# Convolution, feed-forward, spectral mixing and fp8 feed-forward over 56x56 images

A Trainium2 kernel in raw Bass, and a series of changes to it. Each change is traced through the code, then its result is given.

`conv_phase` turns images eight at a time into tokens, applies banded matrices built from the filters, and stores the tokens in `h_dram`. `make_weights` then prepares the weights, and `image_phase` runs turns 0 to `NB`, in which the first half of image n is interleaved with the second half of image n - 1. All engines walk the same stage order over 7 token chunks (`NC`) and 8 spectral chunks (`ND`), with two slots for most chunk buffers and PSUM banks split into a ring of five for ScalarE and three for VectorE. In the turns each hand-over shown is a `Signal` that counts increments per image. Signals of the second half, which starts one turn later, are credited one image at the start, so that turn n can await `n * per + k + 1`.

## The inputs

The reference program's inputs, by name, type and shape:

~~~text
x: float32 [32, 96, 56, 56]
L0_conv_conv_w: float32 [96, 1, 7, 7]
L0_conv_conv_b: float32 [96]
L0_conv_ln_g: float32 [96]
L0_conv_ln_b: float32 [96]
L0_conv_w1: float32 [96, 384]
L0_conv_b1: float32 [384]
L0_conv_w2: float32 [384, 96]
L0_conv_b2: float32 [96]
L0_conv_layer_scale: float32 [96, 1, 1]
L1_attn_w1: float32 [192, 96]
L1_attn_bn1_gamma: float32 [192]
L1_attn_bn1_beta: float32 [192]
L1_attn_bn1_mean: float32 [192]
L1_attn_bn1_var: float32 [192]
L1_attn_r: float32 [192, 192]
L1_attn_i: float32 [192, 192]
L1_attn_rb: float32 [192]
L1_attn_ib: float32 [192]
L1_attn_w2: float32 [96, 192]
L1_attn_bn2_gamma: float32 [96]
L1_attn_bn2_beta: float32 [96]
L1_attn_bn2_mean: float32 [96]
L1_attn_bn2_var: float32 [96]
L1_ffn_W1: float32 [384, 96]
L1_ffn_b1: float32 [384]
L1_ffn_W2: float32 [96, 384]
L1_ffn_b2: float32 [96]
~~~

## The kernel

This version passes the check below. Parts that the changes do not touch are left out, as marked.

~~~python
from contextlib import ExitStack
import concourse.bass as bass
from concourse import mybir
F32 = mybir.dt.float32
F16 = mybir.dt.float16
F8 = mybir.dt.float8e5
ALU = mybir.AluOpType
ACT = mybir.ActivationFunctionType
C = 96
H2 = 192
FF = 384
SIDE = 56
NTOK = SIDE * SIDE
PT = 112
NQ = NTOK // PT
CH = 4
NC = NQ // CH
CW = CH * PT
K1 = PT // 2 + 1
NS = (K1 + 1) // 2
ND = (NS + CH - 1) // CH
NG = 8
NSLOT = NQ + 3
WROW = 1000
WW = SIDE * 9
WCH = 4
WRING = 4
LN0_EPS, LN_EPS, BN_EPS = 1e-5, 1e-5, 1e-5
def chunk_pairs(d):
    return min(CH, NS - CH * d)
class Signal:
    def __init__(self, ctx, nc, name, per, unit=1, lag=0):
        self.sem = ctx.enter_context(nc.semaphore(name))
        self.per, self.unit, self.lag = per, unit, lag
    def credit(self, eng):
        eng.sem_inc(self.sem, self.per * self.unit)
    def wait(self, eng, n, k=None):
        k = self.per - 1 if k is None else k
        value = (n + self.lag) * (self.per * self.unit) + (k + 1) * self.unit
        if isinstance(value, int) and value <= 0:
            return
        eng.wait_ge(self.sem, value)
    def wait_alone(self, eng, n, k, passed):
        self.wait(eng, n, k)
        eng.sem_inc(passed, 1)
def before(n, k, per, ring):
    if k >= ring:
        return n, k - ring
    return n - 1, max(j for j in range(per) if j % ring == k % ring)
def stages(p1, p23, ln0):
    order = []
    if p1:
        order += [("HT", c) for c in range(NC)]
    first3 = 6 if p1 else 5
    for k in range(first3 + NC + 2):
# ... lines 56 to 59 left out
        j = k - first3
        if p23 and 2 * k < ND:
            order.append(("B", 2 * k))
        if p23 and 0 <= j < NC:
# ... lines 64 to 66 left out
        if p23 and 0 <= j - 1 < NC:
            order.append(("F1", j - 1))
        if p23 and 2 * k < ND:
            order += [("C", 2 * k), ("B", 2 * k + 1)]
        if p1 and 0 <= k - 1 < NC:
            order.append(("N", k - 1))
        if p23 and 0 <= j < NC:
            order.append(("N2", j))
        if p23 and 2 * k < ND:
            order += [("W", 2 * k), ("C", 2 * k + 1)]
        if p1 and 0 <= k - 1 < NC:
# ... lines 78 to 95 left out
JOBS = {"M1": [("act", 3)], "B": [("dve", 2)], "M2": [("dve", 1)], "W": [("act", 1)], "IB": [("dve", 1)],
        "T": [("act", 1)], "W1": [("act", 2)], "A": [("act", 2)], "AP": [("dve", 1)], "T2": [("act", 1)],
        "F1": [("act", 3)], "F2": [("act", 1), ("dve", 1)]}
RING = {"act": 5, "dve": 3}
FIRST_BANK = {"act": 0, "dve": 5}
def banks(order, earlier):
    def uses(stages_):
        found, count = [], {"act": 0, "dve": 0}
        for name, c in stages_:
            jobs = [("act" if c % 2 == 0 else "dve", 1)] if name == "HT" else JOBS.get(name, [])
            for ring, n in jobs:
                for m in range(n):
                    found.append(((name, c, ring, m), FIRST_BANK[ring] + count[ring] % RING[ring]))
                    count[ring] += 1
        return found
# ... lines 111 to 116 left out
def hybrid_layers(nc: bass.Bass, x, filters, conv_b, ln_g, ln_b, w1, b1, w2, b2, layer_scale,
                  aw1, bn1, r, i_, rb, ib, aw2, bn2, fw1, fb1, fw2, fb2,
                  ident_c, fa_c, fb_c, ib_c, ia_c, out):
    NB = x.shape[0]
    h_dram = nc.dram_tensor("h_tokens", (NB, PT, NQ, C), F32, kind="Internal").ap()
    g_dram = nc.dram_tensor("outer_spectrum", (2 * K1, NQ, H2), F32, kind="Internal").ap()
    v_dram = nc.dram_tensor("inner_inverse", (PT, NS, C), F32, kind="Internal").ap()
    x_img = x.rearrange("b c h w -> b c (h w)")
    out_img = out.rearrange("b c h w -> b c (h w)")
    conv_phase(nc, x_img, filters, conv_b, ident_c, h_dram)
    image_phase(nc, x_img, h_dram, g_dram, v_dram, ln_g, ln_b, w1, b1, w2, b2, layer_scale, aw1, bn1, r, i_,
                rb, ib, aw2, bn2, fw1, fb1, fw2, fb2, ident_c, fa_c, fb_c, ib_c, ia_c, out_img)
def conv_phase(nc, x_img, filters, conv_b, ident_c, h_dram):
    NGROUP = x_img.shape[0] // NG
    SLOTS_T = 5
    NTB = (NQ + 1 + SLOTS_T - 1) // SLOTS_T
    NLOAD = C // WCH
    NROUND = NLOAD // WRING
    with ExitStack() as ctx:
        def sb(name, shape, dt=F32):
            return ctx.enter_context(nc.sbuf_tensor(name, shape, dt))
# ... lines 138 to 143 left out
        psum = ctx.enter_context(nc.psum_tensor("c_psum", [128, 8, 512], F32))
        consts_loaded = ctx.enter_context(nc.semaphore("c_consts_loaded"))
        pads_zeroed = ctx.enter_context(nc.semaphore("c_pads_zeroed"))
# ... lines 147 to 156 left out
        def _(sp):
            for b in range(NG):
                h_stored[b].credit(sp)
            sp.dma_start(ident[:, :], ident_c).then_inc(consts_loaded, 16)
            sp.dma_start(bias[:, :], bass.AP(conv_b.tensor, 0, [[0, PT], [1, C]])).then_inc(consts_loaded, 16)
            sp.wait_ge(pads_zeroed, 2)
            with sp.Fori(0, NGROUP) as g:
                for b in range(NG):
                    m = before(g, b, NG, 2)
                    turned.wait(sp, m[0], m[1] * NTB + NTB - 1)
                    sp.dma_start(xpad[:, b % 2, SIDE:SIDE + NTOK],
                                 x_img[bass.ds(g * NG + b, 1), :, :].rearrange("o c t -> (o c) t")).then_inc(x_loaded[b % 2].sem, 16)
                h_ready.wait(sp, g)
                for b in range(NG):
                    sp.dma_start(h_dram[bass.ds(g * NG + b, 1), :, :, :].rearrange("o p q c -> (o p) q c"),
                                 xt[:, b, 1:1 + NQ, :]).then_inc(h_stored[b].sem, 16)
            for b in range(NG):
                h_stored[b].wait(sp, NGROUP - 1)
        @block.gpsimd
        def _(pool):
            nc.gpsimd.memset(xpad[:, :, 0:SIDE], 0.0)
            nc.gpsimd.memset(xpad[:, :, SIDE + NTOK:], 0.0).then_inc(pads_zeroed, 1)
            nc.gpsimd.memset(xt[:, :, 0:1, :], 0.0)
            nc.gpsimd.memset(xt[:, :, NSLOT - 1:NSLOT, :], 0.0).then_inc(pads_zeroed, 1)
        @block.scalar
        def _(act):
            def load_filters(n):
                for row in range(2):
                    src = bass.AP(filters.tensor, n * (WCH * WROW) + row, [[9, SIDE], [WROW, WCH], [1, WW]])
                    act.dma_start(wt[row * SIDE:(row + 1) * SIDE, n % WRING, :, :], src).then_inc(filter_loaded[n % WRING].sem, 16)
            filter_ready.credit(act)
            with act.Fori(0, NGROUP) as g:
                filter_ready.wait(act, g - 1)
                for n in range(WRING):
                    load_filters(n)
                for b in range(NG):
                    for j in range(NTB):
                        k = b * NTB + j
                        turned.wait(act, g, k)
                        if j == 0:
                            h_stored[b].wait(act, g - 1)
                        w = min(SLOTS_T, NQ + 1 - SLOTS_T * j)
                        nc.scalar.copy(xt[:, b, 1 + SLOTS_T * j:1 + SLOTS_T * j + w, :],
                                       psum[0:PT, k % 4, 0:w * C].rearrange("p (s c) -> p s c", c=C)
                                       ).then_inc(turned_out.sem, 1)
                for n in range(NLOAD):
                    filter_loaded[n % WRING].wait(act, g, n // WRING)
                    m = before(g, n, NLOAD, 2)
                    summed.wait(act, m[0], (m[1] + 1) * WCH // 2 - 1)
                    nc.scalar.copy(toeplitz[:, n % 2, :, :].rearrange("p c (e x) -> p c e x", e=8),
                                   wt[:, n % WRING, :, :].rearrange("p c (x e) -> p c e x", e=9)[:, :, 0:8, :]
                                   ).then_inc(filter_ready.sem, 1)
                    if n + WRING < NLOAD:
                        filter_ready.wait(act, g, n)
                        load_filters(n + WRING)
        @block.tensor
        def _(pe):
            turned.credit(pe)
            summed.credit(pe)
            pe.wait_ge(consts_loaded, 32)
            pe.wait_ge(pads_zeroed, 2)
            with pe.Fori(0, NGROUP) as g:
                for b in range(NG):
                    x_loaded[b % 2].wait(pe, g, b // 2)
                    for j in range(NTB):
                        k = b * NTB + j
                        if k >= 4:
                            turned_out.wait(pe, g, k - 4)
                        for s in range(min(SLOTS_T, NQ + 1 - SLOTS_T * j)):
                            at = (SLOTS_T * j + s) * PT
                            pair = xpad[:, b % 2, at:at + PT]
                            last = pe.transpose(psum[0:PT, k % 4, s * C:(s + 1) * C], pair, ident[0:C, 0:C])
                        last.then_inc(turned.sem, 1)
                turned_out.wait(pe, g)
                for n in range(NLOAD):
                    filter_ready.wait(pe, g, n)
                    for half in range(WCH // 2):
                        k = n * WCH // 2 + half
                        if k >= 4:
                            h_ready.wait(pe, g, k - 4)
                        for cc in range(2):
                            ch = half * 2 + cc
                            for d in range(4):
                                last = pe.matmul(psum[0:PT, 4 + k % 4, cc * 224:(cc + 1) * 224],
                                                 toeplitz[:, n % 2, ch, 2 * d * SIDE:(2 * d + 2) * SIDE],
                                                 xt[:, :, d:d + NQ, WCH * n + ch],
                                                 start=(d == 0), stop=(d == 3))
                        last.then_inc(summed.sem, 1)
                h_ready.wait(pe, g)
        @block.vector
        def _(dve):
            dve.wait_ge(consts_loaded, 32)
            with dve.Fori(0, NGROUP) as g:
                for k in range(C // 2):
                    summed.wait(dve, g, k)
                    nc.vector.tensor_tensor(
                        xt[:, :, 1:1 + NQ, 2 * k:2 * k + 2].rearrange("p b q c -> p c b q"),
                        psum[0:PT, 4 + k % 4, 0:2 * NG * NQ].rearrange("p (c b q) -> p c b q", c=2, b=NG),
                        bias[:, 2 * k:2 * k + 2].unsqueeze(2).unsqueeze(3).to_broadcast([PT, 2, NG, NQ]),
                        ALU.add).then_inc(h_ready.sem, 1)
def image_phase(nc, x_img, h_dram, g_dram, v_dram, ln_g, ln_b, w1, b1, w2, b2, layer_scale, aw1, bn1, r, i_,
                rb, ib, aw2, bn2, fw1, fb1, fw2, fb2, ident_c, fa_c, fb_c, ib_c, ia_c, out_img):
    NB = x_img.shape[0]
    KF = FF // 128
    with ExitStack() as ctx:
        def sb(name, shape, dt=F32):
            return ctx.enter_context(nc.sbuf_tensor(name, shape, dt))
        def signal(name, per, unit=1):
            return Signal(ctx, nc, name, per, unit)
# ... lines 266 to 277 left out
        spec = sb("spec", [C, 2, 6])
        fw1_q = sb("fw1_q", [C, FF], F8)
        fw2_q = sb("fw2_q", [128, KF, C], F8)
        fb1_q = sb("fb1_q", [128, KF])
        fb2_q = sb("fb2_q", [C, 1])
        minus_half = sb("minus_half", [PT, NQ])
        x_sb = sb("x_sb", [C + 1, NTOK])
        xnt = sb("xnt", [C + 1, 2, CW])
        inner = sb("inner", [PT, NS, H2])
        back = sb("back", [2 * K1 + 1, NQ, C])
        make_weights(nc, ident, outer_dft, inner_dft, inner_inv, outer_inv, ln_gb, w1_sb, b1_sb, w2_sb, skip,
                     aw1_sb, aw2_sb, spec, fw1_q, fw2_q, fb1_q, fb2_q, minus_half, x_sb, xnt, inner, back,
                     ln_g, ln_b, w1, b1, w2, b2, layer_scale, aw1, bn1, r, i_, rb, ib, aw2, bn2, fw1, fb1,
                     fw2, fb2, ident_c, fa_c, fb_c, ib_c, ia_c)
        h = sb("h", [PT, NQ, C])
        hn = sb("hn", [C, NTOK])
        hid = sb("hid", [128, 2, KF, CW])
        t1 = sb("t1", [PT, NQ, C])
        t1_old = sb("t1_old", [PT, NQ, C])
# ... lines 297 to 306 left out
        xn2 = sb("xn2", [PT, 2, CH, C])
        xq = sb("xq", [C, 2, CW], F8)
        h16 = sb("h16", [128, 2, KF, CW], F16)
        hq = sb("hq", [128, 2, KF, CW], F8)
        y16 = sb("y16", [C, 2, CW], F16)
        result = sb("result", [C, NTOK])
        stats = [sb(f"stats{n}", [PT, NQ if n == 0 else CH, 6]) for n in range(3)]
        sums = [sb(f"sums{n}", [PT, 7, NQ if n == 0 else CH]) for n in range(3)]
        psum = ctx.enter_context(nc.psum_tensor("psum", [128, 8, 512], F32))
        passed = ctx.enter_context(nc.semaphore("passed"))
        h_loaded = signal("h_loaded", 1, 16)
        x_loaded = signal("x_loaded", 1, 16)
        t1_moved = signal("t1_moved", 1, 16)
        outer_stored = [signal(f"outer_stored{n}", 4 - n, 16) for n in range(2)]
        inner_loaded = signal("inner_loaded", 4, 16)
        unmixed_stored = [signal(f"unmixed_stored{n}", ND // 2, 16) for n in range(2)]
        back_loaded = signal("back_loaded", 4, 16)
        out_stored = signal("out_stored", 1, 16)
        ln_step = [signal(f"ln_step{n}", 3 * (1 if n == 0 else NC)) for n in range(3)]
        ln0_seen = signal("ln0_seen", 1)
        ln0_ready = signal("ln0_ready", 1)
# ... lines 328 to 343 left out
        outer_done = signal("outer_done", 2 * NC)
        spec_made = signal("spec_made", 2 * ND)
        uw_done = signal("uw_done", 2 * ND)
        pm_done = signal("pm_done", 2 * ND)
        clipped = signal("clipped", 2 * ND)
        both_done = signal("both_done", 2 * ND)
        mix_made = signal("mix_made", ND)
        mixed_done = signal("mixed_done", ND)
        unmix_made = signal("unmix_made", ND)
        unmixed_done = signal("unmixed_done", ND)
        o_made = signal("o_made", NC)
# ... lines 355 to 391 left out
        plans = {kind: (order, banks(order, earlier)) for kind, (order, earlier) in plans.items()}
        def turns(eng, turn):
            turn("first", 0)
            with eng.Fori(1, NB - 1) as n:
                turn("steady", n)
            turn("last", NB - 1)
            turn("after", NB)
        block = ctx.enter_context(nc.Block())
        @block.sync
        def _(sp):
            for s in unmixed_stored + [back_loaded, out_stored]:
                s.credit(sp)
            def image(ap, n):
                return ap[n] if isinstance(n, int) else ap[bass.ds(n, 1)]
            def load_h(n):
                src = h_dram[bass.ds(n, 1), :, :, :].rearrange("o p q c -> (o p) q c")
                sp.dma_start(h[:, :, :], src).then_inc(h_loaded.sem, 16)
            load_h(0)
            def turn(kind, n):
# ... lines 411 to 416 left out
                for name, c in order:
# ... lines 418 to 437 left out
                    if name == "IB":
                        if c == 0:
                            back_loaded.wait(sp, n - 1)
                        unmixed_done.wait(sp, n, c)
                        w = chunk_pairs(c)
                        sp.dma_start(v_dram[:, CH * c:CH * c + w, :], unmixed[:, c % 2, 0:w, :]
                                     ).then_inc(unmixed_stored[c % 2].sem, 16)
                    if name == "IB" and c == ND - 1:
                        for s in unmixed_stored:
                            s.wait(sp, n)
# ... lines 448 to 457 left out
                if p1 and not p23:
                    move_t1(n, False)
                if p23:
                    result_done.wait(sp, n)
                    sp.dma_start(out_img[bass.ds(n - 1, 1), :, :].rearrange("o c t -> (o c) t"), result[:, :]
                                 ).then_inc(out_stored.sem, 16)
            def move_t1(n, old_used):
                xn_done.wait(sp, n)
                if old_used:
                    t2_done.wait(sp, n)
                sp.dma_start(t1_old[:, :, :], t1[:, :, :]).then_inc(t1_moved.sem, 16)
            turns(sp, turn)
            out_stored.wait(sp, NB)
        @block.gpsimd
        def _(pool):
            for s in (clipped, ln2_ready, ln_step[2]):
                s.credit(pool)
            def statistics(which, eps, ready, n, c):
                st, su, step = stats[which], sums[which], ln_step[which]
                w = st.shape[1]
                add, sub, mul = ALU.add, ALU.subtract, ALU.mult
                total, diff, squares, mean, apart, var, rstd = (su[:, k, :] for k in range(7))
                nc.gpsimd.tensor_tensor(total, st[:, :, 1], st[:, :, 4], add)
                nc.gpsimd.tensor_tensor(diff, st[:, :, 1], st[:, :, 4], sub)
                nc.gpsimd.tensor_tensor(squares, st[:, :, 2], st[:, :, 5], add).then_inc(step.sem, 1)
                step.wait_alone(pool, n, 3 * c, passed)
                nc.gpsimd.tensor_scalar(mean, total, 0.5, None, mul)
                nc.gpsimd.tensor_tensor(apart, diff, diff, mul)
                nc.gpsimd.tensor_scalar(var, squares, 4.0 / C, 4 * eps, mul, add).then_inc(step.sem, 1)
                step.wait_alone(pool, n, 3 * c + 1, passed)
                nc.gpsimd.tensor_tensor(var, var, apart, add).then_inc(step.sem, 1)
                step.wait(pool, n, 3 * c + 2)
                nc.gpsimd.tensor_tensor(rstd, var, minus_half[:, 0:w], ALU.pow).then_inc(ready.sem, 1)
            ln0_seen.wait(pool, 0)
            statistics(0, LN0_EPS, ln0_ready, 0, 0)
            def turn(kind, n):
                for name, c in plans[kind][0]:
                    if name == "L0S" and c == NC - 1:
                        ln0_seen.wait(pool, n + 1)
                        statistics(0, LN0_EPS, ln0_ready, n + 1, 0)
                    if name == "M2":
                        ln1_seen.wait(pool, n, c)
                        statistics(1, LN_EPS, ln1_ready, n, c)
                    if name == "AP":
                        ln2_seen.wait(pool, n, c)
                        statistics(2, LN_EPS, ln2_ready, n, c)
                    if name == "B":
                        for m in range(2):
                            j = 2 * c + m
                            pm_done.wait_alone(pool, n, j, passed)
                            part = minus[:, j % 2, :, 0:chunk_pairs(c) * PT // 2]
                            nc.gpsimd.tensor_scalar(part, part, 0.0, None, ALU.max).then_inc(clipped.sem, 1)
            turns(pool, turn)
        @block.scalar
        def _(act):
            for s in (uw_done, mixed_done, xq_done, h16_done, y16_done):
                s.credit(act)
            def turn(kind, n):
                order, plan = plans[kind]
                def bank(name, c, m, w, parts, ring="act"):
                    return psum[0:parts, plan[(name, c, ring, m)][0], 0:w]
                for name, c in order:
                    if name == "HT" and c % 2 == 0:
                        ht_made.wait(act, n, c)
                        if c == 0:
                            m1_made.wait(act, n - 1)
                        nc.scalar.activation(hn_tiles(hn, c), turned_back(bank("HT", c, 0, CW, C)), ACT.Identity,
                                             bias=ln_gb[:, 1:2], scale=ln_gb[:, 0:1]).then_inc(hn_act.sem, 1)
                    if name == "M1":
                        m2_made.wait(act, *before(n, c, NC, 2))
                        for m in range(KF):
                            m1_made.wait(act, n, KF * c + m)
                            nc.scalar.activation(hid[:, c % 2, m, :], bank("M1", c, m, CW, 128), ACT.Gelu,
                                                 bias=b1_sb[:, m:m + 1]).then_inc(gelu_done.sem, 1)
                    if name == "T":
                        xt_made.wait(act, n, c)
                        b, j = before(n, c, NC, 2)
                        a1_made.wait(act, b, 2 * j + 1)
                        nc.scalar.copy(xnt[0:C, c % 2, :], bank("T", c, 0, CW, C)).then_inc(xnt_done.sem, 1)
                    if name == "W1":
                        for m in range(2):
                            j = 2 * c + m
                            a1_made.wait(act, n, j)
                            outer_made.wait(act, *before(n, j, 2 * NC, 4))
                            nc.scalar.activation(act1[:, j % 4, :, :].rearrange("p t h -> p (t h)"),
                                                 bank("W1", c, m, 2 * H2, PT), ACT.Relu).then_inc(act1_done.sem, 1)
                    if name == "A":
                        b, j = before(n, c, NC, 2)
                        outer_stored[c % 2].wait(act, b, j // 2)
                        for m in range(2):
# ... lines 548 to 550 left out
                    if name == "B":
                        w = chunk_pairs(c)
                        for m in range(2):
                            j = 2 * c + m
                            spec_made.wait(act, n, j)
                            pm_done.wait(act, *before(n, j, 2 * ND, 2))
                            re = bank("B", c, m, w * PT, C, "dve").rearrange("p (s k) -> p s k", k=PT)[:, :, 0:PT // 2]
                            for k in range(2):
# ... lines 559 to 561 left out
                            last.then_inc(uw_done.sem, 1)
                    if name == "W":
                        mix_made.wait(act, n, c)
                        unmix_made.wait(act, *before(n, c, ND, 2))
                        w = chunk_pairs(c) * C
                        nc.scalar.copy(mixed[:, c % 2, 0:w], bank("W", c, 0, w, PT)).then_inc(mixed_done.sem, 1)
                    if name == "T2":
                        xt2_made.wait(act, n, c)
                        b, j = before(n, c, NC, 2)
                        f1_made.wait_alone(act, b, KF * j + KF - 1, passed)
                        nc.scalar.activation(xq[:, c % 2, :], bank("T2", c, 0, CW, C), ACT.Copy,
                                             scale=2.0, saturate=False).then_inc(xq_done.sem, 1)
                    if name == "F1":
                        hq_done.wait(act, *before(n, c, NC, 2))
                        for m in range(KF):
                            f1_made.wait(act, n, KF * c + m)
                            nc.scalar.copy(h16[:, c % 2, m, :], bank("F1", c, m, CW, 128)).then_inc(h16_done.sem, 1)
                    if name == "F2":
                        y_made.wait(act, n, c)
                        result_done.wait(act, *before(n, c, NC, 2))
                        nc.scalar.copy(y16[:, c % 2, :], bank("F2", c, 0, CW, C)).then_inc(y16_done.sem, 1)
            turns(act, turn)
        @block.vector
        def _(dve):
            for s in (pm_done, both_done, unmixed_done, t2_done, ln2_seen, xn2_done, relu_done, hq_done,
                      yb_done, result_done):
                s.credit(dve)
            def see(which, tiles, at, seen):
                for j in range(CH):
                    last = nc.vector.bn_stats(stats[which][:, at + j, :], tiles[:, j, :])
                if seen is not None:
                    last.then_inc(seen.sem, 1)
            def normalize(which, dst, src, at, done):
                for j in range(CH):
                    last = nc.vector.tensor_scalar(dst[:, j, :], src[:, j, :], sums[which][:, 3, at + j:at + j + 1],
                                                   sums[which][:, 6, at + j:at + j + 1], ALU.subtract, ALU.mult)
                if done is not None:
                    last.then_inc(done.sem, 1)
            def see0(n, c):
                if c == 0:
                    h_loaded.wait(dve, n)
                see(0, h[:, CH * c:CH * c + CH, :], CH * c, ln0_seen if c == NC - 1 else None)
            def normalize0(n, c):
                if c == 0:
                    ln0_ready.wait(dve, n)
                part = h[:, CH * c:CH * c + CH, :]
                normalize(0, part, part, CH * c, h_normed if c == NC - 1 else None)
# ... lines 609 to 612 left out
            def turn(kind, n):
                order, plan = plans[kind]
                def bank(name, c, m, w, parts):
                    return psum[0:parts, plan[(name, c, "dve", m)][0], 0:w]
                for name, c in order:
                    part = slice(CH * c, CH * c + CH)
                    if name == "HT" and c % 2 == 1:
                        ht_made.wait(dve, n, c)
                        if c == 1:
                            m1_made.wait(dve, n - 1)
                        nc.vector.tensor_scalar(hn_tiles(hn, c), turned_back(bank("HT", c, 0, CW, C)),
                                                ln_gb[:, 0:1], ln_gb[:, 1:2], ALU.mult, ALU.add
                                                ).then_inc(hn_dve.sem, 1)
# ... lines 626 to 633 left out
                    if name == "N":
                        ln1_ready.wait(dve, n, c)
                        xt_made.wait(dve, *before(n, c, NC, 2))
                        normalize(1, xn[:, c % 2, :, :], t1[:, part, :], 0, xn_done)
                    if name == "B":
                        w = chunk_pairs(c)
                        for m in range(2):
                            j = 2 * c + m
                            uw_done.wait(dve, n, j)
                            both_done.wait(dve, *before(n, j, 2 * ND, 2))
                            im = bank("B", c, m, w * PT, C).rearrange("p (s k) -> p s k", k=PT)[:, :, PT // 2:PT]
                            for k in range(2):
                                u = uw[:, j % 2, k, 0:w * PT // 2].rearrange("p (s k) -> p s k", s=w)
                                for dst, sign in ((plus, 0), (minus, 1)):
                                    at = (0 if k else 1) + 4 * sign
                                    last = nc.vector.scalar_tensor_tensor(
                                        out=dst[:, j % 2, k, 0:w * PT // 2].rearrange("p (s k) -> p s k", s=w),
                                        in0=im, scalar=spec[:, m, at:at + 1], in1=u, op0=ALU.mult, op1=ALU.add)
                            last.then_inc(pm_done.sem, 1)
                    if name == "C":
                        w = chunk_pairs(c)
                        mix_made.wait(dve, *before(n, c, ND, 2))
                        for m in range(2):
                            j = 2 * c + m
                            clipped.wait(dve, n, j)
                            for k in range(2):
                                def half(t):
                                    return t[:, j % 2, k, 0:w * PT // 2].rearrange("p (s k) -> p s k", s=w)
                                last = nc.vector.scalar_tensor_tensor(
                                    out=both[:, c % 2, m, 0:w, k * PT // 2:(k + 1) * PT // 2], in0=half(plus),
                                    scalar=0.0, in1=half(minus), op0=ALU.max, op1=ALU.subtract if k else ALU.add)
                            last.then_inc(both_done.sem, 1)
                    if name == "IB":
                        unmix_made.wait(dve, n, c)
                        w = chunk_pairs(c)
                        b, j = before(n, c, ND, 2)
                        unmixed_stored[c % 2].wait(dve, b, j // 2)
                        nc.vector.tensor_copy(unmixed[:, c % 2, 0:w, :].rearrange("p s c -> p (s c)"),
                                              bank("IB", c, 0, w * C, PT)).then_inc(unmixed_done.sem, 1)
                    if name == "AP":
                        o_made.wait(dve, n, c)
                        if c == 0:
                            t1_moved.wait(dve, n - 1)
                        t2t_made.wait(dve, *before(n, c, NC, 4))
                        dst = t2[:, c % 4, :, :]
                        nc.vector.tensor_tensor(dst.rearrange("p t c -> p (t c)"), bank("AP", c, 0, CH * C, PT),
                                                t1_old[:, part, :].rearrange("p t c -> p (t c)"), ALU.add
                                                ).then_inc(t2_done.sem, 1)
                        t2_done.wait(dve, n, c)
                        see(2, dst, 0, ln2_seen)
                    if name == "N2":
                        ln2_ready.wait(dve, n, c)
                        xt2_made.wait(dve, *before(n, c, NC, 2))
                        normalize(2, xn2[:, c % 2, :, :], t2[:, c % 4, :, :], 0, xn2_done)
                    if name == "G":
                        h16_done.wait(dve, n, KF * c + KF - 1)
                        for m in range(KF):
                            v = h16[:, c % 2, m, :]
                            last = nc.vector.tensor_scalar(v, v, fb1_q[:, m:m + 1], 0.0, ALU.add, ALU.max)
                        last.then_inc(relu_done.sem, 1)
                        relu_done.wait(dve, n, c)
                        b, j = before(n, c, NC, 2)
                        y_made.wait_alone(dve, b, j, passed)
                        nc.vector.tensor_copy(hq[:, c % 2, :, :], h16[:, c % 2, :, :], saturate=False
                                              ).then_inc(hq_done.sem, 1)
                    if name == "F2":
                        y16_done.wait(dve, n, c)
                        v = y16[:, c % 2, :]
                        nc.vector.tensor_scalar(v, v, fb2_q[:, 0:1], None, ALU.add).then_inc(yb_done.sem, 1)
                        yb_done.wait(dve, n, c)
                        t2t_made.wait(dve, n, c)
                        if c == 0:
                            out_stored.wait(dve, n - 1)
                        nc.vector.tensor_tensor(result[:, :].rearrange("c (p q) -> c q p", q=NQ)[:, part, :],
                                                bank("F2", c, 0, CW, C).rearrange("c (q p) -> c q p", q=CH),
                                                v.rearrange("c (q p) -> c q p", q=CH), ALU.add
                                                ).then_inc(result_done.sem, 1)
                    if name == "L0S":
                        see0(n + 1, c)
# ... lines 713 to 716 left out
        def _(pe):
            for s in (spec_made, mix_made, unmix_made, o_made, xt2_made, f1_made, y_made, t2t_made):
                s.credit(pe)
            def turn(kind, n):
                order, plan = plans[kind]
                def bank(name, c, m, w, parts, ring="act"):
                    number, earlier = plan[(name, c, ring, m)]
                    if earlier is not None:
                        back_by, (s, step, r_, use) = earlier
                        sig, k = emptied[s](step, r_, use)
                        sig.wait(pe, n - back_by, k)
                    return psum[0:parts, number, 0:w]
# ... lines 729 to 731 left out
                for name, c in order:
# ... lines 733 to 740 left out
                    if name == "M1":
# ... lines 742 to 744 left out
                        for m in range(KF):
                            pe.matmul(bank("M1", c, m, CW, 128), w1_sb[:, m * 128:(m + 1) * 128],
                                      hn[:, c * CW:(c + 1) * CW], start=True, stop=True).then_inc(m1_made.sem, 1)
                    if name == "M2":
                        if c == 0:
# ... lines 750 to 793 left out
                    if name == "W":
                        w = chunk_pairs(c)
                        dst = bank("W", c, 0, w * C, PT)
                        both_done.wait(pe, n, 2 * c + 1)
                        for s in range(w):
                            for m in range(2):
# ... lines 800 to 814 left out
                                             back[:, CH * c + j, :], start=True, stop=True)
                        last.then_inc(o_made.sem, 1)
                    if name == "T2":
                        dst = bank("T2", c, 0, CW, C)
                        xn2_done.wait(pe, n, c)
                        for j in range(CH):
                            last = pe.transpose(dst[:, j * PT:(j + 1) * PT], xn2[:, c % 2, j, :], ident[0:PT, 0:PT])
                        last.then_inc(xt2_made.sem, 1)
                    if name == "F1":
                        for m in range(KF):
                            dst = bank("F1", c, m, CW, 128)
                            xq_done.wait_alone(pe, n, c, passed)
                            pe.matmul(dst, fw1_q[:, m * 128:(m + 1) * 128], xq[:, c % 2, :],
                                      start=True, stop=True).then_inc(f1_made.sem, 1)
                    if name == "F2":
                        dst = bank("F2", c, 0, CW, C)
                        hq_done.wait_alone(pe, n, c, passed)
                        for m in range(KF):
                            last = pe.matmul(dst, fw2_q[:, m, :], hq[:, c % 2, m, :], start=(m == 0), stop=(m == KF - 1))
                        last.then_inc(y_made.sem, 1)
                        dst = bank("F2", c, 0, CW, C, "dve")
                        for j in range(CH):
                            last = pe.transpose(dst[:, j * PT:(j + 1) * PT], t2[:, c % 4, j, :], ident[0:PT, 0:PT])
                        last.then_inc(t2t_made.sem, 1)
            turns(pe, turn)
def hn_tiles(hn, c):
    return hn[:, :].rearrange("c (q p) -> c p q", p=PT)[:, CH * PT // NQ * c:CH * PT // NQ * (c + 1), :]
def turned_back(bank):
    return bank[:, ::-1].rearrange("c (p q) -> c p q", q=NQ)
def make_weights(nc, ident, outer_dft, inner_dft, inner_inv, outer_inv, ln_gb, w1_sb, b1_sb, w2_sb, skip,
                 aw1_sb, aw2_sb, spec, fw1_q, fw2_q, fb1_q, fb2_q, minus_half, x_sb, xnt, inner, back,
                 ln_g, ln_b, w1, b1, w2, b2, layer_scale, aw1, bn1, r, i_, rb, ib, aw2, bn2, fw1, fb1,
                 fw2, fb2, ident_c, fa_c, fb_c, ib_c, ia_c):
    KF = FF // 128
    with ExitStack() as ctx:
        def sb(name, shape, dt=F32):
            return ctx.enter_context(nc.sbuf_tensor(name, shape, dt))
# ... lines 852 to 862 left out
        loaded = ctx.enter_context(nc.semaphore("weights_loaded"))
        ready = ctx.enter_context(nc.semaphore("pool_weights"))
        dve_done = ctx.enter_context(nc.semaphore("dve_weights"))
        row_moved = ctx.enter_context(nc.semaphore("bias_row_moved"))
        block = ctx.enter_context(nc.Block())
        def col(ap, n, at=0, step=1):
            return bass.AP(ap.tensor, at, [[step, n], [1, 1]])
        def spread(ap, n, m):
            return bass.AP(ap.tensor, 0, [[0, n], [1, m]])
# ... lines 872 to 885 left out
        loads += [(fb_f[:, k:k + 1], col(fb1, 128, 128 * k)) for k in range(KF)]
        for m in range(2):
            loads += [(spec[:, m, 0:1], col(r, C, m * C * (H2 + 1), H2 + 1)),
                      (spec[:, m, 1:2], col(i_, C, m * C * (H2 + 1), H2 + 1)),
                      (spec[:, m, 2:3], col(rb, C, m * C)), (spec[:, m, 3:4], col(ib, C, m * C))]
        @block.sync
        def _(sp):
            for dst, src in loads:
                sp.dma_start(dst, src, allow_slow_non_contiguous=True).then_inc(loaded, 16)
            sp.wait_ge(ready, 10)
            sp.dma_start(back[2 * K1:2 * K1 + 1, :, :], scale2[0:1, 2:3, :].to_broadcast([1, NQ, C])
                         ).then_inc(row_moved, 16)
            sp.wait_ge(row_moved, 16)
        @block.gpsimd
        def _(pool):
            nc.gpsimd.memset(halves[:, :], -0.5)
            nc.gpsimd.memset(minus_half[:, :], -0.5)
            nc.gpsimd.memset(inner[:, NS - 1:NS, :], 0.0)
            pool.wait_ge(loaded, 16 * len(loads))
            count = 0
            for bn, sc, half in ((bn1_row, scale1, halves[:, :]), (bn2_row, scale2, halves[0:C, 0:C])):
                steps = [
                    lambda: nc.gpsimd.tensor_scalar(sc[:, 0, :], bn[:, 3, :], 1.0, BN_EPS, ALU.mult, ALU.add),
                    lambda: nc.gpsimd.tensor_tensor(sc[:, 1, :], sc[:, 0, :], half, ALU.pow),
                    lambda: nc.gpsimd.tensor_tensor(sc[:, 1, :], sc[:, 1, :], bn[:, 0, :], ALU.mult),
                    lambda: nc.gpsimd.tensor_tensor(sc[:, 0, :], bn[:, 2, :], sc[:, 1, :], ALU.mult),
                    lambda: nc.gpsimd.tensor_tensor(sc[:, 2, :], bn[:, 1, :], sc[:, 0, :], ALU.subtract),
                ]
                for step in steps:
                    step().then_inc(ready, 1)
                    count += 1
                    pool.wait_ge(ready, count)
        @block.vector
        def _(dve):
            nc.vector.memset(x_sb[C:C + 1, :], 1.0)
            nc.vector.memset(xnt[C:C + 1, :, :], 1.0)
            dve.wait_ge(loaded, 16 * len(loads))
            nc.vector.tensor_tensor(w2_sb[:, :, :], w2_sb[:, :, :],
                                    scale_row[:, :].unsqueeze(1).to_broadcast([128, KF, C]), ALU.mult)
            nc.vector.tensor_tensor(skip[C:C + 1, :], b2_row[C:C + 1, :], scale_row[C:C + 1, :], ALU.mult)
            nc.vector.tensor_scalar(spec[:, :, 4:6], spec[:, :, 0:2], -1.0, None, ALU.mult)
            nc.vector.tensor_copy(fw1_q[:, :], fw1_f[:, :], saturate=False)
            nc.vector.tensor_copy(fw2_q[:, :, :], fw2_f[:, :, :], saturate=False)
            nc.vector.tensor_copy(fb_8[:, 0:KF], fb_f[:, 0:KF], saturate=False)
            nc.vector.tensor_copy(fb_8[0:C, KF:KF + 1], fb_f[0:C, KF:KF + 1], saturate=False).then_inc(dve_done, 1)
            dve.wait_ge(dve_done, 1)
            nc.vector.tensor_copy(fb1_q[:, :], fb_8[:, 0:KF])
            nc.vector.tensor_copy(fb2_q[:, :], fb_8[0:C, KF:KF + 1])
            dve.wait_ge(ready, 10)
            nc.vector.scalar_tensor_tensor(out=aw1_sb[0:C, :], in0=aw1_sb[0:C, :], scalar=2.0,
                                           in1=scale1[0:C, 1, :], op0=ALU.mult, op1=ALU.mult)
            nc.vector.tensor_scalar(ln_gb[:, 0:1], ln_gb[:, 0:1], 2.0, None, ALU.mult)
            nc.vector.tensor_copy(aw1_sb[C:C + 1, :], scale1[C:C + 1, 2, :])
            nc.vector.tensor_tensor(aw2_sb[:, :, :], aw2_sb[:, :, :],
                                    scale2[:, 1:2, :].to_broadcast([C, 2, C]), ALU.mult)
# ... lines 941 to 960 left out
def kernel(**inputs):
# ... lines 962 to 966 left out
    def give(name, a):
        a = np.ascontiguousarray(a)
        arrays[name] = a
        return nc.dram_tensor(name, a.shape, mybir.dt.from_np(a.dtype), kind="ExternalInput").ap()
# ... lines 971 to 992 left out
    out = nc.dram_tensor("out", shape, F32, kind="ExternalOutput").ap()
# ... lines 994 to 997 left out
~~~

## The check

Each version is built for the chip and then run in the instruction-level simulator with its race detector on. The run must end, and the outputs must be finite and agree with the reference within bounds. A version can fail by a data race (a PSUM bank conflict among them), a semaphore race, a deadlock, NaN or inf, wrong values, a read of memory that it has not written, or a refusal by the build. The simulator fills memory that was never written with NaN and refuses most reads of bytes that still belong to an earlier tile.

## Change 1, to the kernel above

~~~diff
--- before.py
+++ after.py
@@ -40,9 +40,6 @@
         if isinstance(value, int) and value <= 0:
             return
         eng.wait_ge(self.sem, value)
-    def wait_alone(self, eng, n, k, passed):
-        self.wait(eng, n, k)
-        eng.sem_inc(passed, 1)
 def before(n, k, per, ring):
     if k >= ring:
         return n, k - ring
@@ -313,7 +310,6 @@
         stats = [sb(f"stats{n}", [PT, NQ if n == 0 else CH, 6]) for n in range(3)]
         sums = [sb(f"sums{n}", [PT, 7, NQ if n == 0 else CH]) for n in range(3)]
         psum = ctx.enter_context(nc.psum_tensor("psum", [128, 8, 512], F32))
-        passed = ctx.enter_context(nc.semaphore("passed"))
         h_loaded = signal("h_loaded", 1, 16)
         x_loaded = signal("x_loaded", 1, 16)
         t1_moved = signal("t1_moved", 1, 16)
@@ -470,7 +466,7 @@
             out_stored.wait(sp, NB)
         @block.gpsimd
         def _(pool):
-            for s in (clipped, ln2_ready, ln_step[2]):
+            for s in (clipped, ln2_ready, ln_step[2], hq_done):
                 s.credit(pool)
             def statistics(which, eps, ready, n, c):
                 st, su, step = stats[which], sums[which], ln_step[which]
@@ -480,11 +476,11 @@
                 nc.gpsimd.tensor_tensor(total, st[:, :, 1], st[:, :, 4], add)
                 nc.gpsimd.tensor_tensor(diff, st[:, :, 1], st[:, :, 4], sub)
                 nc.gpsimd.tensor_tensor(squares, st[:, :, 2], st[:, :, 5], add).then_inc(step.sem, 1)
-                step.wait_alone(pool, n, 3 * c, passed)
+                step.wait(pool, n, 3 * c)
                 nc.gpsimd.tensor_scalar(mean, total, 0.5, None, mul)
                 nc.gpsimd.tensor_tensor(apart, diff, diff, mul)
                 nc.gpsimd.tensor_scalar(var, squares, 4.0 / C, 4 * eps, mul, add).then_inc(step.sem, 1)
-                step.wait_alone(pool, n, 3 * c + 1, passed)
+                step.wait(pool, n, 3 * c + 1)
                 nc.gpsimd.tensor_tensor(var, var, apart, add).then_inc(step.sem, 1)
                 step.wait(pool, n, 3 * c + 2)
                 nc.gpsimd.tensor_tensor(rstd, var, minus_half[:, 0:w], ALU.pow).then_inc(ready.sem, 1)
@@ -504,9 +500,13 @@
                     if name == "B":
                         for m in range(2):
                             j = 2 * c + m
-                            pm_done.wait_alone(pool, n, j, passed)
+                            pm_done.wait(pool, n, j)
                             part = minus[:, j % 2, :, 0:chunk_pairs(c) * PT // 2]
                             nc.gpsimd.tensor_scalar(part, part, 0.0, None, ALU.max).then_inc(clipped.sem, 1)
+                    if name == "G":
+                        relu_done.wait(pool, n, c)
+                        y_made.wait(pool, *before(n, c, NC, 2))
+                        nc.gpsimd.tensor_copy(hq[:, c % 2, :, :], h16[:, c % 2, :, :], saturate=False).then_inc(hq_done.sem, 1)
             turns(pool, turn)
         @block.scalar
         def _(act):
@@ -568,7 +568,7 @@
                     if name == "T2":
                         xt2_made.wait(act, n, c)
                         b, j = before(n, c, NC, 2)
-                        f1_made.wait_alone(act, b, KF * j + KF - 1, passed)
+                        f1_made.wait(act, b, KF * j + KF - 1)
                         nc.scalar.activation(xq[:, c % 2, :], bank("T2", c, 0, CW, C), ACT.Copy,
                                              scale=2.0, saturate=False).then_inc(xq_done.sem, 1)
                     if name == "F1":
@@ -583,8 +583,8 @@
             turns(act, turn)
         @block.vector
         def _(dve):
-            for s in (pm_done, both_done, unmixed_done, t2_done, ln2_seen, xn2_done, relu_done, hq_done,
-                      yb_done, result_done):
+            for s in (pm_done, both_done, unmixed_done, t2_done, ln2_seen, xn2_done, relu_done, yb_done,
+                      result_done):
                 s.credit(dve)
             def see(which, tiles, at, seen):
                 for j in range(CH):
@@ -691,11 +691,6 @@
                             v = h16[:, c % 2, m, :]
                             last = nc.vector.tensor_scalar(v, v, fb1_q[:, m:m + 1], 0.0, ALU.add, ALU.max)
                         last.then_inc(relu_done.sem, 1)
-                        relu_done.wait(dve, n, c)
-                        b, j = before(n, c, NC, 2)
-                        y_made.wait_alone(dve, b, j, passed)
-                        nc.vector.tensor_copy(hq[:, c % 2, :, :], h16[:, c % 2, :, :], saturate=False
-                                              ).then_inc(hq_done.sem, 1)
                     if name == "F2":
                         y16_done.wait(dve, n, c)
                         v = y16[:, c % 2, :]
@@ -821,14 +816,13 @@
                             last = pe.transpose(dst[:, j * PT:(j + 1) * PT], xn2[:, c % 2, j, :], ident[0:PT, 0:PT])
                         last.then_inc(xt2_made.sem, 1)
                     if name == "F1":
+                        xq_done.wait(pe, n, c)
                         for m in range(KF):
-                            dst = bank("F1", c, m, CW, 128)
-                            xq_done.wait_alone(pe, n, c, passed)
-                            pe.matmul(dst, fw1_q[:, m * 128:(m + 1) * 128], xq[:, c % 2, :],
+                            pe.matmul(bank("F1", c, m, CW, 128), fw1_q[:, m * 128:(m + 1) * 128], xq[:, c % 2, :],
                                       start=True, stop=True).then_inc(f1_made.sem, 1)
                     if name == "F2":
                         dst = bank("F2", c, 0, CW, C)
-                        hq_done.wait_alone(pe, n, c, passed)
+                        hq_done.wait(pe, n, c)
                         for m in range(KF):
                             last = pe.matmul(dst, fw2_q[:, m, :], hq[:, c % 2, m, :], start=(m == 0), stop=(m == KF - 1))
                         last.then_inc(y_made.sem, 1)
~~~

The change removes `wait_alone` and `passed`, moves the `hq` copy and the `hq_done` credit from the vector engine to GpSimd, and waits on `xq_done` once per `F1` chunk. Two things are to be checked: whether GpSimd's `hq` copy is ordered after its `h16` inputs and after the matmuls that last read that `hq` slot, and whether nothing depended on the increments of `passed`.

`G` on the vector engine rewrites `h16[:, c % 2]` with three `tensor_scalar` instructions, and the third increments `relu_done`. GpSimd runs `relu_done.wait(pool, n, c)` before its copy. The slot `hq[:, c % 2]` was last read by `F2` of chunk c - 2, or for c = 0 and 1 by chunks 6 and 5 of the turn before, which is what `before(n, c, NC, 2)` returns. `y_made` is incremented by the last of those matmuls, and the Trainium skill's TensorE page says matmuls complete in program order. `hq_done` gets 7 credits, now from GpSimd alone, and 7 increments a turn, so `F2` awaiting 7n + c + 1 is held for its own copy. ScalarE's `F1` awaits `hq_done` for the chunk that `before(n, c, NC, 2)` names, the last one in that slot, before refilling `h16`.

`wait_alone` began with `self.wait(eng, n, k)`, and each replaced site awaits the same signal and index. Only `eng.sem_inc(passed, 1)`, which came after that wait, is gone. The single `xq_done` wait stands ahead of all three `F1` matmuls, and the count never falls. The orders therefore rest on the signals themselves.

Verdict: it passes the check.

Result: the version passed the check.

## Change 2, to the kernel above

~~~diff
--- before.py
+++ after.py
@@ -821,14 +821,13 @@
                             last = pe.transpose(dst[:, j * PT:(j + 1) * PT], xn2[:, c % 2, j, :], ident[0:PT, 0:PT])
                         last.then_inc(xt2_made.sem, 1)
                     if name == "F1":
+                        xq_done.wait(pe, n, c)
                         for m in range(KF):
-                            dst = bank("F1", c, m, CW, 128)
-                            xq_done.wait_alone(pe, n, c, passed)
-                            pe.matmul(dst, fw1_q[:, m * 128:(m + 1) * 128], xq[:, c % 2, :],
+                            pe.matmul(bank("F1", c, m, CW, 128), fw1_q[:, m * 128:(m + 1) * 128], xq[:, c % 2, :],
                                       start=True, stop=True).then_inc(f1_made.sem, 1)
                     if name == "F2":
                         dst = bank("F2", c, 0, CW, C)
-                        hq_done.wait_alone(pe, n, c, passed)
+                        hq_done.wait(pe, n, c)
                         for m in range(KF):
                             last = pe.matmul(dst, fw2_q[:, m, :], hq[:, c % 2, m, :], start=(m == 0), stop=(m == KF - 1))
                         last.then_inc(y_made.sem, 1)
~~~

The change makes the tensor engine wait on `xq_done` once before the `F1` loop, ahead of the bank waits, and wait on `hq_done` in `F2` without incrementing `passed`. Two things are to be checked: whether every `F1` matmul still follows both `xq_done` for its chunk and its bank's release, and whether the first `F2` matmul follows both `hq_done` and its bank's release.

In `F1` the tensor engine's stream is now `xq_done.wait(pe, n, c)`, then for each m the wait inside `bank`, then the matmul. Python evaluates `bank("F1", c, m, CW, 128)` as an argument, so `sig.wait(pe, n - back_by, k)` is queued before the matmul that writes that bank. The awaited `xq_done` value is 7n + c + 1, against 7 credits and one increment per `T2`. It is reached once, ahead of m = 0, and a semaphore that only counts up still satisfies it for m = 1 and 2. ScalarE does not refill `xq[:, c % 2, :]` until `f1_made` reports the third matmul. Nothing is issued on the tensor engine between the two waits, so their exchange moves no work.

In `F2` the line `dst = bank("F2", c, 0, CW, C)` queues the bank's wait, and `hq_done.wait(pe, n, c)` follows with value 7n + c + 1. Both stand before the first of the three matmuls. `wait_alone` made the same comparison first and added to `passed` afterwards, so dropping the addition leaves both orders in place.

Verdict: it passes the check.

Result: the version passed the check.

## Change 3, on top of change 1

~~~diff
--- before.py
+++ after.py
@@ -583,8 +583,8 @@
             turns(act, turn)
         @block.vector
         def _(dve):
-            for s in (pm_done, both_done, unmixed_done, t2_done, ln2_seen, xn2_done, relu_done, yb_done,
-                      result_done):
+            for s in (pm_done, both_done, unmixed_done, t2_done, ln2_seen, xn2_done, relu_done, hq_done,
+                      yb_done, result_done):
                 s.credit(dve)
             def see(which, tiles, at, seen):
                 for j in range(CH):
~~~

The change adds `hq_done` to the semaphores that the vector engine credits at its start. Two things are to be checked: whether the credits that `hq_done` receives from all engines together equal the one image its wait values assume, and whether the `F2` matmuls and the `h16` copies still wait for the `hq` copy of the chunk they name.

GpSimd's list `(clipped, ln2_ready, ln_step[2], hq_done)` already adds one image to `hq_done`, which is 7 counts, since `G` increments it once for each of 7 chunks. The vector engine's list now adds 7 more, so 14 counts stand before any `hq` copy. Chunk c of turn n awaits 7n + c + 1. Turn 1 is the first with second-half stages, and its values run from 8 to 14, so the credits alone satisfy every one.

In turn 1, `hq_done.wait(pe, n, c)` for chunk 5 asks for 13 and passes at once. GpSimd writes `hq[:, 1, :, :]` for that chunk on its own queue, after `relu_done` and `y_made`, and the `F2` matmul reading `hq[:, c % 2, m, :]` is no longer held for that write.

ScalarE's `hq_done.wait(act, *before(n, c, NC, 2))` is void too: chunk 2 asks for 8. That wait guards a copy two chunks older, whereas `F2` needs its own chunk's copy, so the `hq` read is met first. Read and write of `hq` slot 1 are unordered.

Verdict: it fails with a data race.

Result: the version failed with a data race.

~~~text
RaceCondition: Single-core race (core 0)
READ(hq) without proper synchronization with prior op WRITE(hq) which is Pool instruction #236, but this READ is only synchronized with Pool instructions through #235.
Prior Instruction I-2548 :  PL TensorCopy wait:S[y_made]>=R[Pool_tmp_2335] out=[dt.float8e5@hq_set+1344:[[2688, 128], [1, 1344]]] in=[dt.float16@h16_set+1344:[[2688, 128], [1, 1344]]]  update:S[hq_done]++1
Current Instruction I-7016 :  PE Matmult wait:S[hq_done]>=R[PE_tmp_6766] out=[dt.float32@psum_set+512:[[4096, 96], [1, 448]]] in=[dt.float8e5@hq_set+1344:[[2688, 128], [1, 448]], dt.float8e5@fw2_q_set:[[288, 128], [1, 96]]] start_tensor_calc=True stop_tensor_calc=False tile_size=(128, 128) tile_position=(0, 0) 
~~~

## Change 4, to the kernel above

~~~diff
--- before.py
+++ after.py
@@ -470,7 +470,7 @@
             out_stored.wait(sp, NB)
         @block.gpsimd
         def _(pool):
-            for s in (clipped, ln2_ready, ln_step[2]):
+            for s in (clipped, ln2_ready, ln_step[2], hq_done):
                 s.credit(pool)
             def statistics(which, eps, ready, n, c):
                 st, su, step = stats[which], sums[which], ln_step[which]
@@ -480,7 +480,7 @@
                 nc.gpsimd.tensor_tensor(total, st[:, :, 1], st[:, :, 4], add)
                 nc.gpsimd.tensor_tensor(diff, st[:, :, 1], st[:, :, 4], sub)
                 nc.gpsimd.tensor_tensor(squares, st[:, :, 2], st[:, :, 5], add).then_inc(step.sem, 1)
-                step.wait_alone(pool, n, 3 * c, passed)
+                step.wait(pool, n, 3 * c)
                 nc.gpsimd.tensor_scalar(mean, total, 0.5, None, mul)
                 nc.gpsimd.tensor_tensor(apart, diff, diff, mul)
                 nc.gpsimd.tensor_scalar(var, squares, 4.0 / C, 4 * eps, mul, add).then_inc(step.sem, 1)
~~~

The change adds `hq_done` to the semaphores GpSimd credits and replaces the first `wait_alone` in `statistics` with a plain `wait`. Two things are to be checked: whether the total credit given to `hq_done` matches the one image its wait values assume, and whether `mean` and `apart` are computed only after `total` and `diff` are complete.

`hq_done` is in the vector engine's credit list, which adds 7 counts, one per chunk of an image. GpSimd's list now adds another 7, so 14 counts stand before the first `hq` copy. Chunk c of turn n awaits 7n + c + 1, and turn 1, the first with `G` and `F2`, awaits 8 to 14. No copy is needed to reach any of these. In turn 1, `hq_done.wait_alone(pe, n, c, passed)` for chunk 5 asks for 13 and passes on credits. The vector engine writes `hq[:, 1, :, :]` for that chunk after its three `tensor_scalar` instructions, and the `F2` matmul that reads the slot is not held for it. ScalarE's `F1` wait on `hq_done` is void in the same way, but it guards a copy two chunks older, so the `hq` read is met first.

In `statistics`, `squares` still increments `step` and `step.wait(pool, n, 3 * c)` still asks for the same value as before, so `mean` and `apart` follow their inputs. The matmul's read of `hq` slot 1 is left unordered against the copy.

Verdict: it fails with a data race.

Result: the version failed with a data race.

~~~text
RaceCondition: Single-core race (core 0)
READ(hq) without proper synchronization with prior op WRITE(hq) which is DVE instruction #686, but this READ is only synchronized with DVE instructions through #682.
Prior Instruction I-5001 : DVE TensorCopy out=[dt.float8e5@hq_set+1344:[[2688, 128], [1, 1344]]] in=[dt.float16@h16_set+1344:[[2688, 128], [1, 1344]]]  update:S[hq_done]++1
Current Instruction I-7184 :  PE Matmult out=[dt.float32@psum_set+512:[[4096, 96], [1, 448]]] in=[dt.float8e5@hq_set+1344:[[2688, 128], [1, 448]], dt.float8e5@fw2_q_set:[[288, 128], [1, 96]]] start_tensor_calc=True stop_tensor_calc=False tile_size=(128, 128) tile_position=(0, 0) 
~~~

## Change 5, on top of change 1

~~~diff
--- before.py
+++ after.py
@@ -640,7 +640,6 @@
                         for m in range(2):
                             j = 2 * c + m
                             uw_done.wait(dve, n, j)
-                            both_done.wait(dve, *before(n, j, 2 * ND, 2))
                             im = bank("B", c, m, w * PT, C).rearrange("p (s k) -> p s k", k=PT)[:, :, PT // 2:PT]
                             for k in range(2):
                                 u = uw[:, j % 2, k, 0:w * PT // 2].rearrange("p (s k) -> p s k", s=w)
~~~

The change removes the vector engine's wait on `both_done` before stage `B` writes `plus` and `minus`. Two things are to be checked: whether the stage `C` reads of `plus[:, j % 2]` and `minus[:, j % 2]` are ordered as complete before stage `B` overwrites those slots, and whether GpSimd's clip of the same `minus` slot is ordered before that overwrite.

`stages` places `("C", 2 * k), ("B", 2 * k + 1)` side by side. With k = 0, `C` of chunk 0 reads `plus` and `minus` slot 0 for j = 0 and slot 1 for j = 1. `B` of chunk 1 then starts with j = 2 and writes `plus[:, 0, 0]`. The deleted wait asked `both_done` for j = 0, the increment at the end of that pair of reads. What remains is `uw_done` for j = 2. ScalarE gives it after `spec_made` for j = 2 and `pm_done` for j = 0, and `pm_done` reports stage `B` of chunk 0, which precedes the reads. No semaphore edge links the read of `plus` slot 0 to its overwrite. Both are vector instructions, but the Trainium skill's VectorE page says the drain between them is a start-to-start gap and not a data-visibility fence.

GpSimd's clip of `minus` slot 0 for j = 0 is covered: `clipped.wait(dve, n, j)` in `C` stands earlier in the vector engine's stream than `B` of chunk 1. The first unordered pair is therefore the read of `plus` in `C` and its write in `B`.

Verdict: it fails with a data race.

Result: the version failed with a data race.

~~~text
RaceCondition: Single-core race (core 0)
WRITE(plus) without proper synchronization with prior op READ(plus) which is DVE instruction #397, but this WRITE is only synchronized with DVE instructions through #396.
Prior Instruction I-4390 : DVE TensorScalarPtr wait:S[clipped]>=R[DVE_tmp_4370] out=[dt.float32@both_set:[[1792, 96], [112, 4], [1, 56]]] in=[dt.float32@plus_set:[[896, 96], [1, 224]], 0, dt.float32@minus_set:[[896, 96], [1, 224]]] op0=AluOpType.max reverse0=False op1=AluOpType.add reverse1=False apply_transpose=False is_tensor_scalar_addr=False is_scalar_tensor_tensor=True is_tensor_tensor_scan=False negate_second_output=False 
[cut]
~~~

## Change 6, to the kernel above

~~~diff
--- before.py
+++ after.py
@@ -480,7 +480,7 @@
                 nc.gpsimd.tensor_tensor(total, st[:, :, 1], st[:, :, 4], add)
                 nc.gpsimd.tensor_tensor(diff, st[:, :, 1], st[:, :, 4], sub)
                 nc.gpsimd.tensor_tensor(squares, st[:, :, 2], st[:, :, 5], add).then_inc(step.sem, 1)
-                step.wait_alone(pool, n, 3 * c, passed)
+                step.wait(pool, n, 3 * c)
                 nc.gpsimd.tensor_scalar(mean, total, 0.5, None, mul)
                 nc.gpsimd.tensor_tensor(apart, diff, diff, mul)
                 nc.gpsimd.tensor_scalar(var, squares, 4.0 / C, 4 * eps, mul, add).then_inc(step.sem, 1)
~~~

The change replaces the first `wait_alone` in GpSimd's `statistics` with a plain `wait`, leaving out its increment of `passed`. Two things are to be checked: whether `mean`, `apart` and `var` are computed only after `total`, `diff` and `squares` are complete, and whether no instruction or wait relies on the `passed` increment between `step.wait` and the `mean` instruction.

Each call of `statistics` increments `step` three times: at `squares`, at the first `var` and at the second `var`. Before call c of image n the count is n times `per` plus 3c, the credit of `ln_step[2]` standing in for its first image. `step.wait(pool, n, 3 * c)` asks for one more, which only this call's `squares` supplies. `total` and `diff` precede `squares` on the same queue. The Trainium skill's TensorE page calls GpSimd strict FIFO per Q7 core, and its GPSIMD page says an instruction completes when all eight cores are done. The increment therefore covers all three results, and `mean`, `apart` and `var` read them afterwards.

The dropped line is `eng.sem_inc(passed, 1)`, which `wait_alone` ran after `self.wait(eng, n, k)`. `mean` needs `total`, `apart` needs `diff`, and `var` needs `squares`, all produced on GpSimd and reported through `step`. The following waits ask for 3c + 2 and 3c + 3 within the image, supplied by the two `var` instructions, and `passed` enters none of these counts.

Verdict: it passes the check.

Result: the version passed the check.
